# A change to a kernel

A Trainium2 kernel in raw Bass. Each change is traced through the code before it is run; then its result is given, and at the end why.

## The inputs

From the reference program:

~~~python
kernel_name = 'mk_xattn_ffn_d1_seqx_r2_80f759'
_drawn_inputs = setup_inputs
def setup_inputs(seed: int=0):
    np.random.seed(seed)
    _w = jnp.asarray
    def _rec_inputs():
        import jax
        import jax.numpy as jnp
        _rk = jax.random.key(seed)
        x = -0.000125 + 0.9999 * jax.random.normal(jax.random.fold_in(_rk, 1), (8, 100, 512), jnp.float32)
        _lenS = 100 - jax.random.randint(jax.random.fold_in(_rk, 7), (8,), 0, max(1, 100 // 4) + 1, jnp.int32)
        _lenS2 = 722 - jax.random.randint(jax.random.fold_in(_rk, 8), (8,), 0, max(1, 722 // 4) + 1, jnp.int32)
        _ctx_1024P = jax.random.normal(jax.random.fold_in(_rk, 11), (8, 16, 512), jnp.float32)
        _ctx_1024c = jax.random.dirichlet(jax.random.fold_in(_rk, 511), 0.3 * jnp.ones((16,), jnp.float32), (8, 722))
        _ctx_1024t = jnp.einsum('bsk,bkd->bsd', _ctx_1024c, _ctx_1024P)
        _ctx_1024t = _ctx_1024t * jax.lax.rsqrt(jnp.mean(jnp.square(_ctx_1024t)) + 1e-12) * 0.953939
        ctx_1024 = -1.78809e-06 + 0.0312453 * (_ctx_1024t + 0.3 * jax.random.normal(jax.random.fold_in(_rk, 611), (8, 722, 512), jnp.float32))
        return (x, ctx_1024)
    x, ctx_1024 = _rec_inputs()
    def _L0_xattn_setup():
        import jax, jax.numpy as jnp
        import numpy as np
        E, T, H, F = (16, 1024, 512, 2048)
        key = jax.random.key(seed)
        kx, k1, k2, k3 = jax.random.split(key, 4)
        s = 1.0 / np.sqrt(H)
        return {'x': jax.random.normal(kx, (E, T, H), dtype=jnp.float32), 'w1': jax.random.normal(k1, (E, F, H), dtype=jnp.float32) * s, 'v1': jax.random.normal(k2, (E, F, H), dtype=jnp.float32) * s, 'w2': jax.random.normal(k3, (E, F, H), dtype=jnp.float32) * s}
    _L0_xattn_all = _L0_xattn_setup()
    _L0_xattn_in = {k: v for k, v in _L0_xattn_all.items() if k in ()}
    del _L0_xattn_all
    def _L0_ffn_setup():
        import jax, jax.numpy as jnp
        import numpy as np
        B, S, D, F, E = (2, 1024, 512, 1024, 16)
        key = jax.random.key(seed)
        k = jax.random.split(key, 4)
        scale1 = float(np.sqrt(2.0 / D))
        scale2 = float(np.sqrt(2.0 / F))
        return {'h': jax.random.normal(k[0], (B, S, D), dtype=jnp.float32), 'router_w': jax.random.normal(k[1], (D, E), dtype=jnp.float32) * (1.0 / np.sqrt(D)), 'w1': jax.random.normal(k[2], (E, D, F), dtype=jnp.float32) * scale1, 'b1': jnp.zeros((E, F), dtype=jnp.float32), 'w2': jax.random.normal(k[3], (E, F, D), dtype=jnp.float32) * scale2, 'b2': jnp.zeros((E, D), dtype=jnp.float32)}
    _L0_ffn_all = _L0_ffn_setup()
    _L0_ffn_in = {k: v for k, v in _L0_ffn_all.items() if k in ('router_w', 'w1', 'b1', 'w2', 'b2')}
    del _L0_ffn_all
    return {'x': x, 'ctx_1024': ctx_1024, 'L0_ffn_router_w': _L0_ffn_in['router_w'], 'L0_ffn_w1': _L0_ffn_in['w1'], 'L0_ffn_b1': _L0_ffn_in['b1'], 'L0_ffn_w2': _L0_ffn_in['w2'], 'L0_ffn_b2': _L0_ffn_in['b2']}
def setup_inputs(seed=0):
    import zlib
    import numpy as np
    out = dict(_drawn_inputs(seed))
    spreads = {'L0_ffn_b1': (0.0, 0.416), 'L0_ffn_b2': (0.0, 0.407)}
    factors = {}
    for name, (base, spread) in spreads.items():
        noise = np.random.default_rng([zlib.crc32(name.encode()), seed]).standard_normal(out[name].shape)
        drawn = base * np.exp(spread * noise) if base else spread * noise
        out[name] = jnp.asarray(drawn.astype(out[name].dtype))
    for name, factor in factors.items():
        out[name] = (out[name] * factor).astype(out[name].dtype)
    return out
~~~

## The kernel

This version passes the check below. Parts that the changes do not touch are left out, as marked.

~~~python
# ... lines 1 to 4 stand in the diff
F32 = mybir.dt.float32
I32 = mybir.dt.int32
U32 = mybir.dt.uint32
ALU = mybir.AluOpType
ACT = mybir.ActivationFunctionType
AX = mybir.AxisListType
P = 128
NB, T, D, S = 8, 100, 512, 722
E, F = 16, 1024
TOK = NB * T
KD = D // P
KF = F // P
SC = -(-S // P)
CW = [min(P, S - P * c) for c in range(SC)]
# ... lines 19 to 27 stand in the diff
C_ID, C_ONE = 0, P
C_TRI = C_ONE + P
C_EM = C_TRI + T
# ... lines 31 to 55 left out
def build(nc, x, ctx_main, ctx_rest, router, w1, b1, w2, b2, consts, out):
    t_rows = nc.dram_tensor("t_rows", (TOK, D), F32).ap()
    xw_rows = nc.dram_tensor("xw_rows", (2 * TOK, XW), F32).ap()
    xw_by_token = xw_rows.rearrange("(n h) d -> n h d", h=2)
    out_halves = out.rearrange("b t (h d) -> (b t h) d", h=2)
    with ExitStack() as stack:
        def sb(name, shape, dt=F32):
            return stack.enter_context(nc.sbuf_tensor(name, shape, dt))
        def sem(name):
            return stack.enter_context(nc.semaphore(name))
        def sems(name, n):
            return [sem(f"{name}{i}") for i in range(n)]
        W1 = sb("W1", [P, SLOTS, KD, F])
        W2 = sb("W2", [P, SLOTS, KF, D])
# ... lines 70 to 83 stand in the diff
        bn_t, ag_t, ve_t, rs_t = sb("bn_t", [T, 6]), sb("ag_t", [T, 2]), sb("ve_t", [T, 1]), sb("rs_t", [T, 1])
        top, cand, who, gate = sb("top", [T, 1]), sb("cand", [T, E]), sb("who", [T, 1]), sb("gate", [T, 1])
        hot, hot_sum, hot_all = sb("hot", [T, E]), sb("hot_sum", [T, E]), sb("hot_all", [T, NB, E])
        rank_tmp, rank, over = sb("rank_tmp", [T, E]), sb("rank", [T, 1]), sb("over", [T, NTHR])
        quot, quot_all, rest = sb("quot", [T, 1]), sb("quot_all", [T, NB]), sb("rest", [T, 1])
        row_hot = sb("row_hot", [T, NB, BLK])
        cnt_over = ctxT[:, 0, 0:E * NTHR].rearrange("p (e n) -> p e n", e=E)
        before = ctxT[:, 1, 0:E * E].rearrange("p (e n) -> p e n", e=E)
        start_tok = ctxT[0:T, 2, 0:NB * E].rearrange("p (b e) -> p b e", b=NB)
        blk_hot = ctxT[0:T, 3, 0:NB * NCOL].rearrange("p (b n) -> p b n", b=NB)
# ... lines 94 to 113 stand in the diff
        thr = con[:, C_THR:C_THR + NTHR]
        rows64, blks = con[0:T, C_PM:C_PM + BLK], con[0:T, C_BLK:C_BLK + NCOL]
        tok_low = con[0:T, C_TOK:C_TOK + NB]
# ... lines 117 to 134 stand in the diff
            sem(n) for n in ("s_hid", "s_x2", "s_top", "s_cand", "s_who", "s_hot"))
        s_sum, s_rank, s_over, s_quot, s_rest, s_rowhot, s_gate = (
            sem(n) for n in ("s_sum", "s_rank", "s_over", "s_quot", "s_rest", "s_rowhot", "s_gate"))
        s_table, s_blkhot, s_ids, s_g0 = sem("s_table"), sem("s_blkhot"), sem("s_ids"), sem("s_g0")
        s_table2, s_yb_used, s_y_free = sem("s_table2"), sem("s_yb_used"), sem("s_y_free")
        s_apart_v, s_apart_p = sem("s_apart_v"), sem("s_apart_p")
        s_bps, s_hp, s_hTp, s_y = sem("s_bps"), sem("s_hp"), sem("s_hTp"), sem("s_y")
        s_w1_used, s_w2_used = sem("s_w1_used"), sem("s_w2_used")
# ... lines 143 to 231 stand in the diff
                last.then_inc(signal, 1)
            def logits(b):
                pe.wait_ge(s_tT, b + 1)
# ... lines 235 to 293 stand in the diff
            pe.wait_ge(s_blkhot, 1)
            for h in range(2):
                for b in range(NB):
# ... lines 297 to 309 stand in the diff
                    for h in range(2):
                        last = nc.tensor.matmul(p_y[BLK * h:BLK * h + BLK, 0:HD], hT[:, 2 * (c % 4) + c // 4, :],
# ... lines 312 to 321 stand in the diff
                    for h in range(2):
                        last = nc.tensor.matmul(p_h[BLK * h:BLK * h + BLK, :], blkT[:, k, :],
                                                W1[:, slot, k, D * h:D * h + D],
                                                start=(k == 0), stop=(k == KD - 1))
                last.then_inc(s_hp, 1)
                transpose_block(j + 1, s_w1_used if first else None)
                if before_slot is not None:
                    second_layer(j - 1, before_slot)
                pe.wait_ge(s_hc, j + 1)
                for c in range(4):
                    last = nc.tensor.transpose(p_hT[:, P * c:P * c + P], h_pre[:, P * c:P * c + P], ident)
                    if c == 0 and first and before_slot is not None:
# ... lines 334 to 342 stand in the diff
            second_layer(last, (E - 1) % SLOTS)
        @block.scalar
# ... lines 345 to 379 stand in the diff
            gate_tanh(NB - 1)
            def copy_block(j):
                act.wait_ge(s_bps, j + 1)
                nc.scalar.copy(blkT[:, :, :], p_blk[:, :].rearrange("p (k t) -> p k t", k=KD)[:, :, 0:BLK]).then_inc(s_blkT, 1)
# ... lines 384 to 391 left out
        def _(dve):
            def apart():
                dve.sem_inc(s_apart_v, 1)
            def norm(b, src, bn, ag, ve, rs, s_bn, s_ag, s_ve, s_rs, dst, signal):
                nc.vector.bn_stats(bn[:, :], src).then_inc(s_bn, 1)
                dve.wait_ge(s_bn, b + 1)
                apart()
                nc.vector.bn_aggr(ag[:, :], bn[:, :]).then_inc(s_ag, 1)
                dve.wait_ge(s_ag, b + 1)
# ... lines 401 to 409 stand in the diff
                dve.wait_ge(s_top, b + 1)
                nc.vector.scalar_tensor_tensor(out=cand[:, :], in0=p_lg[0:T, 0:E], scalar=top[:, 0:1], in1=e_low,
                                               op0=ALU.is_ge, op1=ALU.mult).then_inc(s_cand, 1)
                dve.wait_ge(s_cand, b + 1)
                nc.vector.tensor_reduce(who[:, :], cand[:, :], AX.X, ALU.min).then_inc(s_who, 1)
                dve.wait_ge(s_who, b + 1)
# ... lines 416 to 422 stand in the diff
                nc.vector.tensor_tensor(hot_sum[:, :], hot_sum[:, :], hot[:, :], ALU.add).then_inc(s_sum, 1)
                dve.wait_ge(s_rank, b + 1)
                nc.vector.tensor_scalar(over[:, :], thr[0:T], rank[:, 0:1], None, ALU.is_le).then_inc(s_over, 1)
                dve.wait_ge(s_over, b + 1)
                nc.vector.tensor_reduce(quot[:, :], over[:, :], AX.X, ALU.add).then_inc(s_quot, 1)
                dve.wait_ge(s_quot, b + 1)
                nc.vector.scalar_tensor_tensor(out=rest[:, :], in0=quot[:, :], scalar=-float(BLK), in1=rank[:, :],
                                               op0=ALU.mult, op1=ALU.add).then_inc(s_rest, 1)
                nc.vector.tensor_scalar(quot_all[:, bass.ds(b, 1)], quot[:, :], 1.0, None, ALU.mult)
                dve.wait_ge(s_rest, b + 1)
# ... lines 433 to 469 stand in the diff
            dve.wait_ge(s_table2, 1)
            nc.vector.tensor_reduce(extra[:, :], cnt_over, AX.X, ALU.add).then_inc(s_table2, 1)
# ... lines 472 to 475 left out
            nc.vector.tensor_reduce(start[:, :], before, AX.X, ALU.add).then_inc(s_table2, 1)
            dve.wait_ge(s_table2, 4)
            nc.vector.tensor_tensor(start[:, :], start[:, :], e_num, ALU.add).then_inc(s_table2, 1)
            dve.wait_ge(s_table2, 5)
            dve.wait_ge(s_rowhot, 2 * NB)
            nc.vector.tensor_tensor(start_tok, hot_all[:, :, :], start[0:T, :].unsqueeze(1).to_broadcast([T, NB, E]),
                                    ALU.mult).then_inc(s_table2, 1)
# ... lines 483 to 487 left out
            nc.vector.tensor_reduce(blk_of[:, :], start_tok, AX.X, ALU.add).then_inc(s_table2, 1)
            dve.wait_ge(s_table2, 7)
            nc.vector.tensor_tensor(blk_of[:, :], blk_of[:, :], quot_all[:, :], ALU.add).then_inc(s_table2, 1)
# ... lines 491 to 498 left out
            nc.vector.tensor_scalar(id_tok[:, :], p_rk[:, 0:NCOL], float(TOK), None, ALU.add).then_inc(s_ids, 1)
            nc.vector.tensor_scalar(id_half[:, :], p_rk[:, 0:NCOL], 2.0, halves, ALU.mult, ALU.add).then_inc(s_ids, 1)
# ... lines 501 to 522 stand in the diff
            last = blocks_of_experts(dve, unit)
            finish(last, (E - 1) % SLOTS)
        @block.gpsimd
        def _(pool):
            def apart():
                pool.sem_inc(s_apart_p, 1)
# ... lines 529 to 598 stand in the diff
    def laid(a, shape, order):
        return np.ascontiguousarray(np.transpose(np.reshape(np.asarray(a), shape), order))
# ... lines 601 to 620 left out
~~~

## The check

Each version is built for the chip and then run in the instruction-level simulator with its race detector on. The run must end, and the outputs must be finite and agree with the reference within bounds. A version can fail by a data race, a semaphore race, a deadlock, NaN or inf, wrong values, a read of memory that it has not written, or a refusal by the build. The simulator fills memory that was never written with NaN and refuses most reads of bytes that still belong to an earlier tile.

## Change 1, to the kernel above

~~~diff
--- before.py
+++ after.py
@@ -1,4 +1,5 @@
 from contextlib import ExitStack
+from itertools import chain
 import numpy as np
 import concourse.bass as bass
 from concourse import mybir
@@ -19,9 +20,10 @@
 SA = 3 * P
 BLK = 64
 MAXB = E - 1 + -(-(TOK - E + 1) // BLK)
-NCOL = MAXB + 1
+NCOL = MAXB + 2
 NTHR = TOK // BLK
-SLOTS = 4
+SLOTS = 3
+RING = 3
 HD = D // 2
 XW = HD + 1
 EPS = 1e-5
@@ -70,14 +72,14 @@
         con = sb("con", [P, C_ALL])
         rw = sb("rw", [P, KD, E])
         b1s = sb("b1s", [P, E, KF])
-        xin = sb("xin", [T, 2, D])
-        work = sb("work", [P, 2 * SC * D])
+        xin = sb("xin", [T, RING, D])
+        work = sb("work", [P, RING * SC * D])
         ctxT = sb("ctxT", [P, KD, S])
         xn = sb("xn", [T, D])
         xnT = sb("xnT", [P, KD, T])
         hid = sb("hid", [T, S])
         hidT = sb("hidT", [P, SC, T])
-        xw = sb("xw", [T, 2, 2, XW])
+        xw = sb("xw", [T, RING, 2, XW])
         tn = sb("tn", [T, D])
         tT = sb("tT", [P, KD, T])
         bn_x, ag_x, ve_x, rs_x = sb("bn_x", [T, 6]), sb("ag_x", [T, 2]), sb("ve_x", [T, 1]), sb("rs_x", [T, 1])
@@ -94,20 +96,22 @@
         extra, start, blk_of = sb("extra", [P, E]), sb("start", [P, E]), sb("blk_of", [T, NB])
         ends = sb("ends", [P, E + 1], I32)
         id_tok, id_half = sb("id_tok", [P, NCOL], U32), sb("id_half", [P, NCOL], U32)
-        at_t, at_x, at_out = sb("at_t", [P, 1], U32), sb("at_x", [P, 1], U32), sb("at_out", [P, 1], U32)
-        cxs = [work[:, SC * D * i:SC * D * (i + 1)].rearrange("p (c d) -> p c d", c=SC) for i in range(2)]
+        at_t, at_x, at_out = ([sb(f"{n}{i}", [P, 1], U32) for i in range(2)] for n in ("at_t", "at_x", "at_out"))
+        cxs = [work[:, SC * D * i:SC * D * (i + 1)].rearrange("p (c d) -> p c d", c=SC) for i in range(RING)]
         used = [0]
         def part2(n):
             used[0] += n
-            assert used[0] <= 2 * SC * D
+            assert used[0] <= RING * SC * D
             return work[:, used[0] - n:used[0]]
-        g_t = part2(D)
-        g_x = part2(XW)
+        g_t = [part2(D) for _ in range(2)]
+        g_x2 = part2(2 * XW)
+        g_x = [g_x2[:, XW * i:XW * i + XW] for i in range(2)]
         blkT = part2(KD * BLK).rearrange("p (k t) -> p k t", k=KD)
         h_pre = part2(D)
         hT = part2(KF * BLK).rearrange("p (c t) -> p c t", c=KF)
         y_b = part2(HD)
-        y_out = part2(HD)
+        y_out2 = part2(2 * HD)
+        y_out = [y_out2[:, HD * i:HD * i + HD] for i in range(2)]
         b2s = part2(SLOTS * HD).rearrange("p (s d) -> p s d", s=SLOTS)
         ident, ones = con[:, C_ID:C_ID + P], con[:, C_ONE:C_ONE + P]
         tri, e_low = con[0:T, C_TRI:C_TRI + T], con[0:T, C_EM:C_EM + E]
@@ -117,18 +121,20 @@
         e_before = con[:, C_LT:C_LT + E * E].rearrange("p (e n) -> p e n", e=E)
         e_num, halves, neg_half = con[:, C_E:C_E + E], con[:, C_HALF:C_HALF + 1], con[0:T, C_NH:C_NH + 1]
         bank = [stack.enter_context(nc.psum_tensor(f"bank{i}", [P, 512], F32)) for i in range(8)]
-        p_xa, p_xb, p_t, p_att, p_lg, p_rk = bank[0], bank[1], bank[2], bank[5], bank[6], bank[7]
-        p_c = bank[3:5]
+        p_xa, p_xb, p_t, p_att, p_lg = bank[0], bank[1], bank[2], bank[6], bank[7]
+        p_rk = p_lg[:, 64:128]
+        p_c = bank[3:6]
         p_h, p_hT, p_blk, p_y = bank[0], bank[1], bank[2], bank[5]
         s_con, s_out0 = sem("s_con"), sem("s_out0")
-        s_x, s_ctx = sems("s_x", 2), sems("s_ctx", 2)
+        s_x, s_ctx = sems("s_x_in", RING), sems("s_ctx", RING)
         s_w1, s_w2, s_b2 = sems("s_w1", SLOTS), sems("s_w2", SLOTS), sems("s_b2", SLOTS)
-        s_trow, s_xwrow = sem("s_trow"), sems("s_xwrow", 2)
+        s_trow, s_xwrow = sem("s_trow"), sems("s_xwrow", RING)
         s_x1ps, s_tps, s_cps, s_lgps = sem("s_x1ps"), sem("s_tps"), sem("s_cps"), sem("s_lgps")
         s_hps, s_xnps, s_att, s_rkps = sem("s_hps"), sem("s_xnps"), sem("s_att"), sem("s_rkps")
         s_cntps, s_idps = sem("s_cntps"), sem("s_idps")
-        s_gelu, s_tT, s_ctxT, s_hidT = sem("s_gelu"), sem("s_tT"), sem("s_ctxT"), sem("s_hidT")
+        s_gelu, s_tT, s_ctxA, s_hidT = sem("s_gelu"), sem("s_tT"), sem("s_ctxA"), sem("s_hidT")
         s_tanh, s_xnT = sem("s_tanh"), sem("s_xnT")
+        s_ctxD = sem("s_ctxD")
         s_bnx, s_agx, s_vex, s_rsx, s_xn = (sem(n) for n in ("s_bnx", "s_agx", "s_vex", "s_rsx", "s_xn"))
         s_bnt, s_agt, s_vet, s_rst, s_t = (sem(n) for n in ("s_bnt", "s_agt", "s_vet", "s_rst", "s_t"))
         s_hid, s_x2, s_top, s_cand, s_who, s_hot = (
@@ -143,89 +149,93 @@
         s_blkT, s_act = sem("s_blkT"), sem("s_act")
         s_hc, s_hb, s_yb, s_yo = sem("s_hc"), sem("s_hb"), sem("s_yb"), sem("s_yo")
         s_at_t, s_at_x, s_at_out = sem("s_at_t"), sem("s_at_x"), sem("s_at_out")
-        s_gt, s_gx, s_done = sem("s_gt"), sem("s_gx"), sem("s_done")
+        s_gt, s_gx, s_done = sems("s_gt", 2), sem("s_gx"), sem("s_done")
         block = stack.enter_context(nc.Block())
         def batches(eng, step):
-            step(0, 0, True, False)
-            with eng.Fori(0, (NB - 2) // 2) as i:
-                for u in range(2):
-                    step(2 * i + (1 + u), (1 + u) % 2, False, False)
-            step(NB - 1, (NB - 1) % 2, False, True)
+            step(0, 0, 0, True, False)
+            with eng.Fori(0, (NB - 2) // RING) as i:
+                for u in range(RING):
+                    step(RING * i + (1 + u), i + (1 + u) // RING, (1 + u) % RING, False, False)
+            step(NB - 1, (NB - 1) // RING, (NB - 1) % RING, False, True)
         def last_block(eng):
             return eng.value_load(ends[0:1, E:E + 1], min_val=E - 1, max_val=MAXB - 1)
         def blocks_of_experts(eng, unit):
-            def rest_of(e, slot, first, end):
+            def rest_of(e, rnd, slot, first, end):
                 with eng.If(end > first + 1):
                     with eng.Fori(first + 1, end) as j:
-                        unit(j, e, slot, slot, False)
-            def expert(e, slot):
+                        unit(j, e, rnd, slot, slot, False)
+            def expert(e, rnd, slot):
                 first = eng.value_load(ends[0:1, bass.ds(e - 1, 1)], min_val=1, max_val=MAXB - 1)
                 end = eng.value_load(ends[0:1, bass.ds(e, 1)], min_val=2, max_val=MAXB)
-                unit(first, e, slot, (slot - 1) % SLOTS, True)
-                rest_of(e, slot, first, end)
+                unit(first, e, rnd, slot, (slot - 1) % SLOTS, True)
+                rest_of(e, rnd, slot, first, end)
             end = eng.value_load(ends[0:1, 0:1], min_val=1, max_val=MAXB - E + 1)
-            unit(0, 0, 0, None, True)
-            rest_of(0, 0, 0, end)
+            unit(0, 0, 0, 0, None, True)
+            rest_of(0, 0, 0, 0, end)
             with eng.Fori(0, (E - 1) // SLOTS) as g:
                 for s in range(SLOTS):
-                    expert(SLOTS * g + (1 + s), (1 + s) % SLOTS)
-            for e in range(1 + SLOTS * ((E - 1) // SLOTS), E):
-                expert(e, e % SLOTS)
+                    expert(SLOTS * g + (1 + s), g + (1 + s) // SLOTS, (1 + s) % SLOTS)
+            assert (E - 1) % SLOTS == 0
             return last_block(eng)
         @block.sync
         def _(sp):
             def load_batch(b):
-                sp.dma_start(xin[:, b % 2, :], x[b]).then_inc(s_x[b % 2], 16)
-                sp.dma_start(cxs[b % 2][:, 0:SC - 1, :], ctx_main[b]).then_inc(s_ctx[b % 2], 16)
-                sp.dma_start(cxs[b % 2][0:CW[-1], SC - 1, :], ctx_rest[b]).then_inc(s_ctx[b % 2], 16)
+                r = b % RING
+                sp.dma_start(xin[:, r, :], x[b]).then_inc(s_x[r], 16)
+                sp.dma_start(cxs[r][:, 0:SC - 1, :], ctx_main[b]).then_inc(s_ctx[r], 16)
+                sp.dma_start(cxs[r][0:CW[-1], SC - 1, :], ctx_rest[b]).then_inc(s_ctx[r], 16)
+            def load_half(dst, src, signal):
+                n = dst.shape[1] // 2
+                for h in range(2):
+                    sp.dma_start(dst[:, n * h:n * h + n], src[:, n * h:n * h + n]).then_inc(signal, 16)
             load_batch(0)
             sp.dma_start(con[:, :], consts).then_inc(s_con, 16)
             sp.dma_start(rw[:, :, :], router).then_inc(s_con, 16)
             sp.dma_start(b1s[:, :, :], b1).then_inc(s_con, 16)
             load_batch(1)
+            load_batch(2)
             for b in range(NB):
-                if b % 2 == 0:
-                    sp.dma_start(W1[:, b // 2], w1[b // 2]).then_inc(s_w1[b // 2], 16)
-                else:
-                    sp.dma_start(W2[:, b // 2], w2[b // 2]).then_inc(s_w2[b // 2], 16)
-                if b + 2 < NB:
+                if b // 2 < SLOTS:
+                    W, w, signal = (W1, w1, s_w1) if b % 2 == 0 else (W2, w2, s_w2)
+                    load_half(W[:, b // 2], w[b // 2], signal[b // 2])
+                sp.wait_ge(s_t, b + 1)
+                sp.dma_start(t_rows[T * b:T * b + T, :], tn[:, :]).then_inc(s_trow, 16)
+                if b + RING < NB:
                     sp.wait_ge(s_att, b + 1)
                     sp.wait_ge(s_x2, b + 1)
-                    load_batch(b + 2)
-                sp.wait_ge(s_t, b + 1)
-                sp.dma_start(t_rows[T * b:T * b + T, :], tn[:, :]).then_inc(s_trow, 16)
+                    load_batch(b + RING)
                 sp.wait_ge(s_gate, b + 1)
-                sp.dma_start(xw_by_token[T * b:T * b + T], xw[:, b % 2]).then_inc(s_xwrow[b % 2], 16)
+                sp.dma_start(xw_by_token[T * b:T * b + T], xw[:, b % RING]).then_inc(s_xwrow[b % RING], 16)
             sp.wait_ge(s_att, NB)
             for s in range(SLOTS):
                 for h in range(2):
                     sp.dma_start(b2s[BLK * h:BLK * h + BLK, s], b2[s, h].partition_broadcast(BLK)
                                  ).then_inc(s_b2[s], 16)
+            def load_expert(e, rnd, s):
+                one = bass.ds(e, 1)
+                sp.wait_ge(s_w1_used, e - 1)
+                load_half(W1[:, s], w1[one].rearrange("o p k f -> (o p) k f"), s_w1[s])
+                sp.wait_ge(s_w2_used, e - 2)
+                sp.wait_ge(s_w1[s], 32 * rnd + 16)
+                load_half(W2[:, s], w2[one].rearrange("o p k f -> (o p) k f"), s_w2[s])
+                sp.wait_ge(s_yb_used, e - 2)
+                for h in range(2):
+                    sp.dma_start(b2s[BLK * h:BLK * h + BLK, s], b2[one, h].partition_broadcast(BLK)
+                                 ).then_inc(s_b2[s], 16)
             with sp.Fori(1, E // SLOTS) as g:
                 for s in range(SLOTS):
-                    e = SLOTS * g + s
-                    sp.wait_ge(s_w1_used, e - 2)
-                    sp.dma_start(W1[:, s], w1[bass.ds(e, 1)].rearrange("o p k f -> (o p) k f")
-                                 ).then_inc(s_w1[s], 16)
-                    sp.wait_ge(s_w2_used, e - 3)
-                    sp.dma_start(W2[:, s], w2[bass.ds(e, 1)].rearrange("o p k f -> (o p) k f")
-                                 ).then_inc(s_w2[s], 16)
-                    sp.wait_ge(s_yb_used, e - 3)
-                    for h in range(2):
-                        sp.dma_start(b2s[BLK * h:BLK * h + BLK, s],
-                                     b2[bass.ds(e, 1), h].partition_broadcast(BLK)
-                                     ).then_inc(s_b2[s], 16)
+                    load_expert(SLOTS * g + s, g, s)
+            load_expert(E - 1, E // SLOTS, 0)
         @block.tensor
         def _(pe):
-            def transpose_context(b, par, groups):
-                for c in groups:
-                    if not (isinstance(b, int) and b == 0 and c < 2):
-                        pe.wait_ge(s_ctxT, 6 * b + (c - 1))
-                    for k in range(KD):
-                        last = nc.tensor.transpose(p_c[c % 2][:, P * k:P * k + CW[c]],
-                                                   cxs[par][0:CW[c], c, P * k:P * k + P],
-                                                   ident[0:CW[c], 0:CW[c]])
-                    last.then_inc(s_cps, 1)
+            def context_transposes(place, c):
+                for k in range(KD):
+                    last = nc.tensor.transpose(p_c[c % 3][:, P * k:P * k + CW[c]],
+                                               cxs[place][0:CW[c], c, P * k:P * k + P],
+                                               ident[0:CW[c], 0:CW[c]])
+                    if k == KD - 1:
+                        last.then_inc(s_cps, 1)
+                    yield
             def transpose_rows(src, signal):
                 for k in range(KD):
                     last = nc.tensor.transpose(p_t[:, T * k:T * k + T], src[:, P * k:P * k + P], ident[0:T, 0:T])
@@ -235,59 +245,93 @@
                 for k in range(KD):
                     last = nc.tensor.matmul(p_lg[0:T, 0:E], tT[:, k, :], rw[:, k, :],
                                             start=(k == 0), stop=(k == KD - 1))
-                last.then_inc(s_lgps, 1)
+                    if k == KD - 1:
+                        last.then_inc(s_lgps, 1)
+                    yield
             def ranks(b):
                 pe.wait_ge(s_hot, b + 1)
                 pe.wait_ge(s_sum, b + 1)
                 nc.tensor.matmul(p_rk[0:T, 0:E], tri, hot[:, :], start=True, stop=False)
                 nc.tensor.matmul(p_rk[0:T, 0:E], ones[0:T, 0:T], hot_sum[:, :],
                                  start=False, stop=True).then_inc(s_rkps, 1)
-            def step(b, par, first, last_batch):
-                nxt = (par + 1) % 2
-                pe.wait_ge(s_ctxT, 6 * b + 6)
+                yield
+            def run(*work):
+                for w in work:
+                    for _ in w:
+                        pass
+            def step(b, rnd, place, first, last_batch):
+                nxt = (place + 1) % RING
+                pe.wait_ge(s_ctxD, b + 1)
+                pe.wait_ge(s_ctxA, 5 * b + 5)
                 pe.wait_ge(s_xnT, b + 1)
                 if not first:
                     pe.wait_ge(s_hidT, b)
-                for dst, lo, hi in ((p_xa, 0, SA), (p_xb, SA, S)):
+                if not last_batch:
+                    pe.wait_ge(s_ctx[nxt], 32 * (rnd + (place + 1) // RING) + 32)
+                    small = chain(*(context_transposes(nxt, c) for c in range(3)))
+                else:
+                    small = iter(())
+                for i, (dst, lo, hi) in enumerate(((p_xa, 0, SA), (p_xb, SA, S))):
                     for k in range(KD):
                         last = nc.tensor.matmul(dst[0:T, 0:hi - lo], xnT[:, k, :], ctxT[:, k, lo:hi],
                                                 start=(k == 0), stop=(k == KD - 1))
-                last.then_inc(s_x1ps, 1)
+                        if i == 1 and k == KD - 1:
+                            last.then_inc(s_x1ps, 1)
+                        next(small, None)
+                        if k % 2:
+                            next(small, None)
+                run(small)
                 if not first:
                     pe.wait_ge(s_t, b)
                     transpose_rows(tn, s_tps)
                 if not last_batch:
-                    pe.wait_ge(s_ctx[nxt], 16 * b + (48 - 16 * nxt))
-                    transpose_context(b + 1, nxt, range(0, SC // 2))
-                if not first:
-                    logits(b - 1)
+                    pe.wait_ge(s_ctxD, b + 2)
+                    run(context_transposes(nxt, 3))
                 pe.wait_ge(s_hid, b + 1)
                 for c in range(SC):
                     last = nc.tensor.transpose((p_xa if c < 3 else p_xb)[0:CW[c], T * (c % 3):T * (c % 3) + T],
                                                hid[:, P * c:P * c + CW[c]], ident[0:T, 0:T])
                 last.then_inc(s_hps, 1)
                 if not last_batch:
-                    transpose_context(b + 1, nxt, range(SC // 2, SC))
-                if not first:
-                    ranks(b - 1)
-                if not last_batch:
+                    pe.wait_ge(s_ctxA, 5 * b + 6)
+                    run(context_transposes(nxt, 4))
                     pe.wait_ge(s_xn, b + 2)
+                    if not first:
+                        pe.wait_ge(s_tT, b)
                     transpose_rows(xn, s_xnps)
                 pe.wait_ge(s_hidT, b + 1)
+                if not last_batch:
+                    pe.wait_ge(s_ctxA, 5 * b + 7)
+                early = [iter(()) if first else logits(b - 1), iter(()) if last_batch else context_transposes(nxt, 5)]
                 for c in range(SC):
-                    last = nc.tensor.matmul(p_att[0:T, :], hidT[0:CW[c], c, :], cxs[par][0:CW[c], c, :],
+                    last = nc.tensor.matmul(p_att[0:T, :], hidT[0:CW[c], c, :], cxs[place][0:CW[c], c, :],
                                             start=(c == 0), stop=(c == SC - 1))
-                last.then_inc(s_att, 1)
+                    if c == SC - 1:
+                        last.then_inc(s_att, 1)
+                    if c < 2:
+                        next(early[0], None)
+                        next(early[0], None)
+                    elif c < 4:
+                        next(early[1], None)
+                        next(early[1], None)
+                    elif c == 4 and not first:
+                        run(early[0], ranks(b - 1))
+                run(*early)
             pe.wait_ge(s_con, 48)
             pe.wait_ge(s_ctx[0], 32)
-            transpose_context(0, 0, range(SC))
+            for c in range(SC):
+                if c == 3:
+                    pe.wait_ge(s_ctxD, 1)
+                if c > 3:
+                    pe.wait_ge(s_ctxA, c - 3)
+                run(context_transposes(0, c))
             pe.wait_ge(s_xn, 1)
             transpose_rows(xn, s_xnps)
             batches(pe, step)
             pe.wait_ge(s_t, NB)
             transpose_rows(tn, s_tps)
-            logits(NB - 1)
-            ranks(NB - 1)
+            run(logits(NB - 1))
+            run(ranks(NB - 1))
             pe.wait_ge(s_sum, NB + 1)
             nc.tensor.matmul(p_lg[:, 0:E], ones[0:T, :], hot_sum[:, :], start=True, stop=True
                              ).then_inc(s_cntps, 1)
@@ -297,13 +341,22 @@
                     last = nc.tensor.matmul(p_rk[BLK * h:BLK * h + BLK, 0:NCOL], row_hot[:, b, :], blk_hot[:, b, :],
                                             start=(b == 0), stop=(b == NB - 1))
             last.then_inc(s_idps, 1)
-            def transpose_block(j, used_sem=None):
-                pe.wait_ge(s_gt, 16 * j + 16)
+            def transpose_from(j, par, used_sem):
+                buf = g_t[par]
+                pe.wait_ge(s_gt[par], 8 * j + (16 - 8 * par))
                 for k in range(KD):
-                    last = nc.tensor.transpose(p_blk[:, P * k:P * k + P], g_t[:, P * k:P * k + P], ident)
+                    last = nc.tensor.transpose(p_blk[:, P * k:P * k + P], buf[:, P * k:P * k + P], ident)
                     if k == 0 and used_sem is not None:
                         last.then_inc(used_sem, 1)
                 last.then_inc(s_bps, 1)
+            def transpose_block(j, used_sem=None):
+                if isinstance(j, int):
+                    transpose_from(j, j % 2, used_sem)
+                else:
+                    with pe.If(pe.snap(j % 2) > 0):
+                        transpose_from(j, 1, used_sem)
+                    with pe.Else():
+                        transpose_from(j, 0, used_sem)
             def second_layer(j, slot):
                 pe.wait_ge(s_act, j + 1)
                 for c in range(KF):
@@ -312,10 +365,10 @@
                                                 W2[:, slot, c, HD * h:HD * h + HD],
                                                 start=(c == 0), stop=(c == KF - 1))
                 last.then_inc(s_y, 1)
-            def unit(j, e, slot, before_slot, first):
+            def unit(j, e, rnd, slot, before_slot, first):
                 pe.wait_ge(s_blkT, j + 1)
                 if first:
-                    pe.wait_ge(s_w1[slot], loads(e, slot))
+                    pe.wait_ge(s_w1[slot], 32 * rnd + 32)
                 if before_slot is not None:
                     pe.wait_ge(s_hc, j)
                 for k in range(KD):
@@ -334,9 +387,7 @@
                         last.then_inc(s_w2_used, 1)
                 last.then_inc(s_hTp, 1)
                 if first:
-                    pe.wait_ge(s_w2[slot], loads(e, slot))
-            def loads(e, slot):
-                return 4 * e + (16 - 4 * slot)
+                    pe.wait_ge(s_w2[slot], 32 * rnd + 32)
             pe.wait_ge(s_table, 1)
             transpose_block(0)
             last = blocks_of_experts(pe, unit)
@@ -345,35 +396,37 @@
         def _(act):
             def copy_context(b, groups):
                 for c in groups:
-                    act.wait_ge(s_cps, 6 * b + (c + 1))
+                    act.wait_ge(s_cps, SC * b + (c + 1))
                     nc.scalar.copy(ctxT[:, :, P * c:P * c + CW[c]],
-                                   p_c[c % 2][:, :].rearrange("p (k f) -> p k f", k=KD)[:, :, 0:CW[c]]
-                                   ).then_inc(s_ctxT, 1)
+                                   p_c[c % 3][:, :].rearrange("p (k f) -> p k f", k=KD)[:, :, 0:CW[c]]
+                                   ).then_inc(s_ctxA, 1)
             def copy_rows(dst, wait, signal, b):
                 act.wait_ge(wait, b + 1)
                 nc.scalar.copy(dst[:, :, :], p_t[:, 0:KD * T].rearrange("p (k t) -> p k t", k=KD)).then_inc(signal, 1)
             def gate_tanh(b):
                 act.wait_ge(s_top, b + 1)
                 nc.scalar.activation(gate[:, :], top[:, :], ACT.Tanh, scale=0.5).then_inc(s_tanh, 1)
-            def step(b, par, first, last_batch):
+            def step(b, rnd, place, first, last_batch):
                 act.wait_ge(s_x1ps, b + 1)
-                nc.scalar.activation(hid[:, 0:SA], p_xa[0:T, 0:SA], ACT.Gelu_apprx_tanh)
+                nc.scalar.activation(hid[:, 0:SA], p_xa[0:T, 0:SA], ACT.Gelu_apprx_tanh).then_inc(s_gelu, 1)
                 nc.scalar.activation(hid[:, SA:S], p_xb[0:T, 0:S - SA], ACT.Gelu_apprx_tanh).then_inc(s_gelu, 1)
+                if not last_batch:
+                    copy_context(b + 1, (1, 2))
                 if not first:
                     copy_rows(tT, s_tps, s_tT, b - 1)
                 if not last_batch:
-                    copy_context(b + 1, range(0, SC // 2))
+                    copy_context(b + 1, (3,))
                 act.wait_ge(s_hps, b + 1)
                 nc.scalar.copy(hidT[:, 0:3, :], p_xa[:, 0:3 * T].rearrange("p (c t) -> p c t", c=3))
                 nc.scalar.copy(hidT[:, 3:5, :], p_xb[:, 0:2 * T].rearrange("p (c t) -> p c t", c=2))
                 nc.scalar.copy(hidT[0:CW[5], 5, :], p_xb[0:CW[5], 2 * T:3 * T]).then_inc(s_hidT, 1)
                 if not last_batch:
-                    copy_context(b + 1, range(SC // 2, SC))
+                    copy_context(b + 1, (4,))
+                    copy_rows(xnT, s_xnps, s_xnT, b + 1)
+                    copy_context(b + 1, (5,))
                 if not first:
                     gate_tanh(b - 1)
-                if not last_batch:
-                    copy_rows(xnT, s_xnps, s_xnT, b + 1)
-            copy_context(0, range(SC))
+            copy_context(0, range(1, SC))
             copy_rows(xnT, s_xnps, s_xnT, 0)
             batches(act, step)
             copy_rows(tT, s_tps, s_tT, NB - 1)
@@ -401,9 +454,9 @@
                 nc.vector.tensor_scalar(ve[:, :], ag[:, 1:2], EPS, None, ALU.add).then_inc(s_ve, 1)
                 dve.wait_ge(s_rs, b + 1)
                 nc.vector.tensor_scalar(dst, src, ag[:, 0:1], rs[:, 0:1], ALU.subtract, ALU.mult).then_inc(signal, 1)
-            def norm_x(b, par, loads):
-                dve.wait_ge(s_x[par], loads)
-                norm(b, xin[:, par, :], bn_x, ag_x, ve_x, rs_x, s_bnx, s_agx, s_vex, s_rsx, xn[:, :], s_xn)
+            def norm_x(b, rnd, place):
+                dve.wait_ge(s_x[place], 16 * rnd + 16)
+                norm(b, xin[:, place, :], bn_x, ag_x, ve_x, rs_x, s_bnx, s_agx, s_vex, s_rsx, xn[:, :], s_xn)
             def route(b):
                 dve.wait_ge(s_lgps, b + 1)
                 nc.vector.tensor_reduce(top[:, :], p_lg[0:T, 0:E], AX.X, ALU.max).then_inc(s_top, 1)
@@ -416,7 +469,7 @@
                 nc.vector.tensor_scalar(hot[:, :], e_low, who[:, 0:1], None, ALU.is_equal).then_inc(s_hot, 1)
                 here = hot_all[:, bass.ds(b, 1), :].rearrange("p o e -> p (o e)")
                 nc.vector.tensor_scalar(here, e_low, who[:, 0:1], None, ALU.is_equal).then_inc(s_rowhot, 1)
-            def place(b, par):
+            def rank_and_gate(b, place):
                 dve.wait_ge(s_rkps, b + 1)
                 nc.vector.tensor_tensor_reduce(rank_tmp[:, :], p_rk[0:T, 0:E], hot[:, :], 1.0, 0.0,
                                                ALU.mult, ALU.add, rank[:, :]).then_inc(s_rank, 1)
@@ -433,37 +486,42 @@
                 here = row_hot[:, bass.ds(b, 1), :].rearrange("p o n -> p (o n)")
                 nc.vector.tensor_scalar(here, rows64, rest[:, 0:1], None, ALU.is_equal).then_inc(s_rowhot, 1)
                 dve.wait_ge(s_tanh, b + 1)
-                nc.vector.tensor_scalar(xw[:, par, 0, HD:XW], gate[:, :], 0.5, 0.5, ALU.mult, ALU.add)
-                nc.vector.tensor_scalar(xw[:, par, 1, HD:XW], gate[:, :], 0.5, 0.5, ALU.mult, ALU.add
+                nc.vector.tensor_scalar(xw[:, place, 0, HD:XW], gate[:, :], 0.5, 0.5, ALU.mult, ALU.add)
+                nc.vector.tensor_scalar(xw[:, place, 1, HD:XW], gate[:, :], 0.5, 0.5, ALU.mult, ALU.add
                                         ).then_inc(s_gate, 1)
-            def step(b, par, first, last_batch):
-                nxt = (par + 1) % 2
-                dve.wait_ge(s_gelu, b + 1)
+            def copy_context(b):
+                dve.wait_ge(s_cps, SC * b + 1)
+                nc.vector.tensor_copy(ctxT[:, :, 0:P], p_c[0][:, :].rearrange("p (k f) -> p k f", k=KD)
+                                      ).then_inc(s_ctxD, 1)
+            def step(b, rnd, place, first, last_batch):
+                if not last_batch:
+                    dve.wait_ge(s_xnps, b + 1)
+                    norm_x(b + 1, rnd + (place + 1) // RING, (place + 1) % RING)
+                    dve.wait_ge(s_x1ps, b + 1)
+                    copy_context(b + 1)
+                dve.wait_ge(s_gelu, 2 * b + 1)
                 nc.vector.tensor_tensor(hid[:, 0:SA], hid[:, 0:SA], p_xa[0:T, 0:SA], ALU.mult)
+                dve.wait_ge(s_gelu, 2 * b + 2)
                 nc.vector.tensor_tensor(hid[:, SA:S], hid[:, SA:S], p_xb[0:T, 0:S - SA], ALU.mult).then_inc(s_hid, 1)
                 if not first:
                     route(b - 1)
-                if not last_batch:
-                    norm_x(b + 1, nxt, pair_loads(b + 1, nxt))
-                if not first:
-                    place(b - 1, nxt)
+                    rank_and_gate(b - 1, (place - 1) % RING)
                 dve.wait_ge(s_att, b + 1)
-                dve.wait_ge(s_xwrow[par], pair_loads(b, par))
-                x2 = xw[:, par, :, 0:HD]
-                nc.vector.tensor_tensor(x2, xin[:, par, :].rearrange("p (h d) -> p h d", h=2),
+                dve.wait_ge(s_xwrow[place], 16 * rnd + 16)
+                x2 = xw[:, place, :, 0:HD]
+                nc.vector.tensor_tensor(x2, xin[:, place, :].rearrange("p (h d) -> p h d", h=2),
                                         p_att[0:T, :].rearrange("p (h d) -> p h d", h=2), ALU.add).then_inc(s_x2, 1)
                 dve.wait_ge(s_x2, b + 1)
                 dve.wait_ge(s_trow, 16 * b + 16)
                 norm(b, x2, bn_t, ag_t, ve_t, rs_t, s_bnt, s_agt, s_vet, s_rst,
                      tn[:, :].rearrange("p (h d) -> p h d", h=2), s_t)
-            def pair_loads(b, par):
-                return 8 * b + (16 - 8 * par)
             nc.vector.memset(hot_sum[:, :], 0.0).then_inc(s_sum, 1)
             dve.wait_ge(s_con, 48)
-            norm_x(0, 0, 16)
+            norm_x(0, 0, 0)
+            copy_context(0)
             batches(dve, step)
             route(NB - 1)
-            place(NB - 1, (NB - 1) % 2)
+            rank_and_gate(NB - 1, (NB - 1) % RING)
             dve.wait_ge(s_cntps, 1)
             nc.vector.tensor_tensor(cnt_over, p_lg[:, 0:E].unsqueeze(2).to_broadcast([P, E, NTHR]),
                                     thr.unsqueeze(1).to_broadcast([P, E, NTHR]), ALU.is_gt).then_inc(s_table2, 1)
@@ -501,22 +559,26 @@
             def finish(j, slot):
                 dve.wait_ge(s_y, j + 1)
                 nc.vector.tensor_tensor(y_b, p_y[:, 0:HD], b2s[:, slot], ALU.add).then_inc(s_yb, 1)
-                dve.wait_ge(s_yb, j + 1)
+                odd = dve.snap(j % 2) if not isinstance(j, int) else j % 2
+                xg = g_x2[:, bass.ds(odd * XW, HD)]
+                gates = g_x2[:, bass.ds(odd * XW + HD, 1)]
+                yo = y_out2[:, bass.ds(odd * HD, HD)]
                 dve.wait_ge(s_gx, 16 * j + 16)
                 dve.wait_ge(s_y_free, j + 1)
-                nc.vector.scalar_tensor_tensor(out=y_out, in0=y_b, scalar=g_x[:, HD:XW], in1=g_x[:, 0:HD],
+                dve.wait_ge(s_yb, j + 1)
+                nc.vector.scalar_tensor_tensor(out=yo, in0=y_b, scalar=gates, in1=xg,
                                                op0=ALU.mult, op1=ALU.add).then_inc(s_yo, 1)
-            def unit(j, e, slot, before_slot, first):
+            def unit(j, e, rnd, slot, before_slot, first):
                 dve.wait_ge(s_hp, j + 1)
                 nc.vector.tensor_copy(h_pre, p_h[:, :]).then_inc(s_hc, 1)
                 if before_slot is not None:
                     finish(j - 1, before_slot)
                     if first:
                         dve.sem_inc(s_yb_used, 1)
+                bias = b1s[:, bass.ds(e, 1), :].rearrange("p o c -> p (o c)").unsqueeze(2).to_broadcast([P, KF, BLK])
                 if first:
-                    dve.wait_ge(s_b2[slot], 8 * e + (32 - 8 * slot))
+                    dve.wait_ge(s_b2[slot], 32 * rnd + 32)
                 dve.wait_ge(s_hTp, j + 1)
-                bias = b1s[:, bass.ds(e, 1), :].rearrange("p o c -> p (o c)").unsqueeze(2).to_broadcast([P, KF, BLK])
                 nc.vector.tensor_tensor(hT[:, :, :], p_hT[:, :].rearrange("p (c t) -> p c t", c=KF), bias, ALU.add
                                         ).then_inc(s_hb, 1)
             dve.wait_ge(s_table, 1)
@@ -529,70 +591,90 @@
             def inverse_root(b, ve, rs, s_ve, s_rs):
                 pool.wait_ge(s_ve, b + 1)
                 nc.gpsimd.tensor_tensor(rs[:, :], ve[:, :], neg_half, ALU.pow).then_inc(s_rs, 1)
-            def step(b, par, first, last_batch):
+            def step(b, rnd, place, first, last_batch):
                 if not last_batch:
                     inverse_root(b + 1, ve_x, rs_x, s_vex, s_rsx)
                 inverse_root(b, ve_t, rs_t, s_vet, s_rst)
             pool.sem_inc(s_trow, 16)
-            pool.sem_inc(s_xwrow[0], 16)
-            pool.sem_inc(s_xwrow[1], 16)
+            for r in range(RING):
+                pool.sem_inc(s_xwrow[r], 16)
             bound_t, bound_x = pool.to_reg(TOK - 1), pool.to_reg(2 * TOK - 1)
             pool.wait_ge(s_con, 48)
             inverse_root(0, ve_x, rs_x, s_vex, s_rsx)
             batches(pool, step)
-            def gather_t(j, column):
-                nc.gpsimd.tensor_copy(at_t[:, :], id_tok[:, column]).then_inc(s_at_t, 1)
+            def column(j):
+                return slice(j, j + 1) if isinstance(j, int) else bass.ds(j, 1)
+            def gather_t(j, par):
+                nc.gpsimd.tensor_copy(at_t[par][:, :], id_tok[:, column(j)]).then_inc(s_at_t, 1)
                 pool.wait_ge(s_at_t, j + 1)
                 apart()
-                nc.gpsimd.indirect_dma_start(g_t[0:BLK], None, t_rows, bass.IndirectOffsetOnAxis(ap=at_t[0:BLK, :], axis=0),
-                                             bounds_check=bound_t, oob_is_err=False).then_inc(s_gt, 16)
-            def gather_x(j, column):
-                nc.gpsimd.tensor_copy(at_x[:, :], id_half[:, column]).then_inc(s_at_x, 1)
+                nc.gpsimd.indirect_dma_start(g_t[par][0:BLK], None, t_rows,
+                                             bass.IndirectOffsetOnAxis(ap=at_t[par][0:BLK, :], axis=0),
+                                             bounds_check=bound_t, oob_is_err=False).then_inc(s_gt[par], 16)
+            def gather_x(j, par):
+                nc.gpsimd.tensor_copy(at_x[par][:, :], id_half[:, column(j)]).then_inc(s_at_x, 1)
                 pool.wait_ge(s_at_x, j + 1)
                 apart()
-                nc.gpsimd.indirect_dma_start(g_x, None, xw_rows, bass.IndirectOffsetOnAxis(ap=at_x[:, :], axis=0),
+                nc.gpsimd.indirect_dma_start(g_x[par], None, xw_rows,
+                                             bass.IndirectOffsetOnAxis(ap=at_x[par][:, :], axis=0),
                                              bounds_check=bound_x, oob_is_err=False).then_inc(s_gx, 16)
-            def scatter(j, column):
-                nc.gpsimd.tensor_copy(at_out[:, :], id_half[:, column]).then_inc(s_at_out, 1)
+            def scatter(j, par):
+                nc.gpsimd.tensor_copy(at_out[par][:, :], id_half[:, column(j)]).then_inc(s_at_out, 1)
                 pool.wait_ge(s_at_out, j + 1)
                 pool.wait_ge(s_yo, j + 1)
                 apart()
-                nc.gpsimd.indirect_dma_start(out_halves, bass.IndirectOffsetOnAxis(ap=at_out[:, :], axis=0), y_out,
-                                             None, bounds_check=bound_x, oob_is_err=False).then_inc(s_done, 16)
+                nc.gpsimd.indirect_dma_start(out_halves, bass.IndirectOffsetOnAxis(ap=at_out[par][:, :], axis=0),
+                                             y_out[par], None, bounds_check=bound_x, oob_is_err=False
+                                             ).then_inc(s_done, 16)
             pool.wait_ge(s_idps, 1)
-            nc.gpsimd.memset(g_t, 0.0).then_inc(s_g0, 1)
-            nc.gpsimd.memset(g_x, 0.0).then_inc(s_g0, 1)
+            for g in (*g_t, g_x2):
+                nc.gpsimd.memset(g, 0.0).then_inc(s_g0, 1)
             pool.wait_ge(s_trow, 16 * NB + 16)
-            for p in range(2):
-                pool.wait_ge(s_xwrow[p], 8 * NB + 16)
             pool.wait_ge(s_ids, 2)
-            pool.wait_ge(s_g0, 2)
+            pool.wait_ge(s_g0, 3)
+            gather_t(0, 0)
+            gather_t(1, 1)
+            for r in range(RING):
+                pool.wait_ge(s_xwrow[r], 16 * (1 + len(range(r, NB, RING))))
+            gather_x(0, 0)
             last = last_block(pool)
-            gather_t(0, slice(0, 1))
-            gather_x(0, slice(0, 1))
-            pool.wait_ge(s_gt, 16)
-            pool.wait_ge(s_bps, 1)
-            gather_t(1, slice(1, 2))
-            pool.sem_inc(s_y_free, 1)
-            def step2(j):
+            def block_step(j, par, scatters=True):
                 pool.wait_ge(s_bps, j + 1)
                 apart()
-                gather_t(j + 1, bass.ds(j + 1, 1))
-                if not isinstance(j, int):
-                    pool.wait_ge(s_done, 16 * (j - 1))
-                pool.sem_inc(s_y_free, 1)
-                scatter(j - 1, slice(0, 1) if isinstance(j, int) else bass.ds(j - 1, 1))
-                pool.wait_ge(s_gx, 16 * j)
+                gather_t(j + 2, par)
+                if scatters:
+                    if not isinstance(j, int):
+                        pool.wait_ge(s_done, 16 * (j - 1))
+                    pool.sem_inc(s_y_free, 1)
+                    scatter(j - 1, 1 - par)
+                pool.wait_ge(s_gx, 16 * j + 16)
                 apart()
-                gather_x(j, bass.ds(j, 1))
-            step2(1)
+                gather_x(j + 1, 1 - par)
+            pool.sem_inc(s_y_free, 1)
+            block_step(0, 0, scatters=False)
+            block_step(1, 1)
             with pool.Fori(2, last + 1) as j:
-                step2(j)
+                with pool.If(pool.snap(j % 2) > 0):
+                    block_step(j, 1)
+                with pool.Else():
+                    block_step(j, 0)
             pool.wait_ge(s_done, 16 * last)
-            pool.sem_inc(s_y_free, 1)
-            scatter(last, bass.ds(last, 1))
+            apart()
+            with pool.If(pool.snap(last % 2) > 0):
+                scatter(last, 1)
+            with pool.Else():
+                scatter(last, 0)
             pool.wait_ge(s_done, 16 * last + 16)
-            pool.wait_ge(s_gt, 16 * last + 32)
+            apart()
+            with pool.If(pool.snap(last % 2) > 0):
+                for par in range(2):
+                    pool.wait_ge(s_gt[par], 8 * last + 24)
+                pool.sem_inc(s_apart_p, 1)
+            with pool.Else():
+                pool.wait_ge(s_gt[0], 8 * last + 32)
+                pool.wait_ge(s_gt[1], 8 * last + 16)
+                pool.sem_inc(s_apart_p, 1)
+            pool.wait_ge(s_gx, 16 * last + 32)
 def kernel(x, ctx_1024, L0_ffn_router_w, L0_ffn_w1, L0_ffn_b1, L0_ffn_w2, L0_ffn_b2):
     import concourse.bacc as bacc
     from concourse.bass_utils import run_bass_kernel_spmd
~~~

### Trace

1. Hunks in order.
   - Constants: `NCOL = MAXB + 2`, `SLOTS = 3`, `RING = 3`.
   - Buffers: `xin`, `work`, `xw` get three places; `at_*`, `g_t`, `g_x`, `y_out` are doubled.
   - PSUM: `p_c = bank[3:6]`, `p_att` bank 6, `p_lg` bank 7, `p_rk = p_lg[:, 64:128]`.
   - Semaphores: `s_ctxT` becomes `s_ctxA` and `s_ctxD`; `s_gt` becomes two.
   - `batches` and `blocks_of_experts` carry `rnd`.
   - SP: loads in halves, `load_expert` with a new wait.
   - PE: context transposes interleaved, parity branches. ACT: chunks 1 to 5 only. DVE: chunk 0, earlier `norm_x`, parity offsets in `finish`. Pool: `gather_t` two blocks ahead, `gather_x` one.

2. Space. Per partition, W1 and W2 fall by 32 KiB, `work` grows by 12 KiB, `xin` by 2 KiB, `xw` by 2056 bytes. The total shrinks. `part2` takes 1024+514+256+512+512+256+512+768 = 4354 of 9216 elements.

3. Columns. `MAXB` = 15 + 13 = 28, so `NCOL` = 30. `last` is at most 27, and `gather_t(last+2)` reads column 29, the final one. `p_rk` has 64 columns, and `blk_hot` takes 240 of 722. All fit.

4. Batch counters. Trips give b=1 (rnd 0, place 1), b=2 (0, 2), b=3 (1, 0), b=6 (2, 0), b=7 (2, 1). Two trips of three cover 1 to 6. `s_x` waits 16*rnd+16 and `s_ctx` waits 32*rnd+32, which are whole loads. Load b+3 follows `sp.wait_ge(s_att, b + 1)` and `s_x2`, so the place is free and its earlier increments are finished.

5. Context banks. Could PE overwrite an unread chunk?
   - Chunks 0 to 2 of b+1 follow `s_ctxD` b+1 and `s_ctxA` 5b+5, which count every copy of batch b.
   - Chunk 3 (bank 3) waits `s_ctxD` b+2. Chunk 4 waits `s_ctxA` 5b+6, chunk 1's copy. Chunk 5 waits 5b+7, chunk 2's.
   - The interleave calls `next(small)` 12 times for 12 transposes.
   - `ctxT` is overwritten by DVE and ACT only after `s_x1ps` b+1.
   In the prologue, chunks 4 and 5 wait for `s_ctxA` 1 and 2.

6. Does a middle step hang? DVE needs `s_xnps` b+1, from the previous step, then chunk 0 and `s_x1ps`. ACT does the gelus, chunks 1 and 2, tT, chunk 3. PE produces chunk 3 before it waits for `s_hid`, then `s_hps`, chunk 4, the xn transpose, and chunk 5 within the attention group. ACT's order (hidT, 4, xnT, 5, tanh) agrees. `ranks(b-1)` needs `s_hot`, whose route needs only logits from c=0 and 1. The chain ends. `p_t` is guarded by `s_tT` and `s_xnT`.

7. Bank 7 now holds logits and ranks. `ranks` waits `s_hot`, after both DVE reads of `p_lg`. The next logits follow `s_t`, which is after the rank read. For the final count matmul, `s_sum` NB+1 comes from an add behind the rank read on DVE, whose queue is strict FIFO. The logits group is closed before the rank group's start clears bits; the Trainium skill's PSUM page says a first matmul clears the whole bank's bits in its quadrants, and no open group is there. `p_att` is in bank 6.

8. The hid halves: DVE waits `s_gelu` 2b+1 and reads bank 0 while ACT reads bank 1. The banks differ.

9. Pool, blocks. Tested with j = 0, 1, 2.
   - `gather_t(j+2)` follows `s_bps` j+1, so `g_t[par]` has been read. Waits 8j+16 (even) and 8j+8 (odd) are whole gathers on separate semaphores.
   - `gather_x(j+1)` reuses the buffer of j-1; `scatter(j-1)` has waited `s_yo` j first.
   - `y_out`: `s_y_free` 3 is given at j=2 after `s_done` 16, and `finish(2)` asks for 3. At the end it is last+1, as asked.
   - `s_gx` has one gather in flight, by `pool.wait_ge(s_gx, 16 * j + 16)`.
   - Ending: `s_gt` totals for last+3 gathers are 8*last+24 each if odd, 32 and 16 if even; `s_gx` is 16*last+32. All match.
   The first gathers follow `s_g0` 3, `s_ids` 2 and the whole `s_trow` count.

10. Expert slots. Expert e enters the slot of e-3. `s_w1_used` rises in e-2's first unit, giving e-1, so e-3's W1 is done; `s_w2_used` and `s_yb_used` need e-2. SP's experts are 3 to 14 and then 15 with rnd 5, slot 0; PE's g=4, s=2 gives rnd 5, slot 0. Final waits are 32*rnd+32, both halves.

11. The new wait in `load_expert`. `load_half(W1[:, s], ...)` issues two DMAs, each `.then_inc(signal, 16)` on `s_w1[s]`, with nothing between them. Behind the wait for `s_w2_used` comes `sp.wait_ge(s_w1[s], 32 * rnd + 16)`. For e=3, s=0, rnd=1: the count stands at 32, both halves are in flight, and the wait asks for 48. Which increments bring 48?
   - Half 0 alone, half 1 alone, or engine counts from both. The Trainium skill's DMA page states that completion is not FIFO per issuing engine, and that two DMAs in flight on one semaphore let a wait pass on the other's counts.
   - Does an earlier line order the halves? `s_w1_used` precedes both, and `s_w2_used` concerns another buffer. None does.
   - Is any data guarded by the wait? W2's slot is guarded by `s_w2_used`, and PE uses 32*rnd+32, so no weight is read early. The wait only paces the queue.
   It is nevertheless a wait that two unordered increments can meet, and every reload from expert 3 on runs it.

12. Other DMA semaphores: `s_con` is awaited at 48 of 48, `s_b2` at both halves; `s_trow`, `s_xwrow` and `s_done` have one DMA in flight between waits. No other partial count of concurrent DMAs exists.

13. Dynamic names: `snap(j % 2)` with `If`/`Else` and `bass.ds(odd * XW, HD)` keep offsets within `g_x2`, ending at 514. Each branch increments once. Whether the builder accepts `%` and `pe.Else()` is not shown by the printed lines.

14. Weighing. Ring counts, banks, block parity and slot reuse close. The remaining fault is step 11: the half-load wait on `s_w1[s]` is ambiguous on every schedule, though harmless to data. The forecast is a semaphore race at the first reload, expert 3. The doubt is whether the detector takes two DMAs of one SP queue as ordered, in which case the version would pass.

Verdict before the run: it fails with a semaphore race (chance of passing: 42 in 100).

### Result

The version failed with a semaphore race.

~~~text
SemaphoreRace: SP (I-168) waits for semaphore $108 s_w10 >= 48, which can be met by SP (I-154) (incremented it to 48) and also by SP (I-159) (incremented it to 64): on hardware the wait may pass after either.
~~~

## Trying a fix

Step 11 found this. Semaphore `s_w10` is `s_w1[0]`. Its wait for 48 is `32 * rnd + 16` with `rnd` 1, and I-154 and I-159 are the unordered W1 halves. The repair must count both; waiting for 64 still holds W2 behind W1.

~~~diff
--- before.py
+++ after.py
@@ -217,5 +217,5 @@
                 load_half(W1[:, s], w1[one].rearrange("o p k f -> (o p) k f"), s_w1[s])
                 sp.wait_ge(s_w2_used, e - 2)
-                sp.wait_ge(s_w1[s], 32 * rnd + 16)
+                sp.wait_ge(s_w1[s], 32 * rnd + 32)
                 load_half(W2[:, s], w2[one].rearrange("o p k f -> (o p) k f"), s_w2[s])
                 sp.wait_ge(s_yb_used, e - 2)
~~~

For every reload the wait now equals the sum of all W1 halves issued into that slot, so neither half can be left out. The next load of the slot is issued behind this wait on SP. No deadlock arises, since both halves are already issued. W2 starts after the whole of W1 instead of one half. No space or count changes; the remaining risk is a hidden fault in the large rewrite of banks and block parity. Chance of passing: 83 in 100.

The patched version passed the check.

The run confirms the wait for `32 * rnd + 32` in build and simulator; the patched version was not run on a chip. The ambiguity is gone, but with more order than needed: W2's load loses its overlap with W1's second half. "The repair must count both" is false: a semaphore of its own for the first half would also make the wait unambiguous and keep that overlap.

## Why change 1 failed

The deciding rule is in the message: a wait that either of two increments can meet is refused. Where a wait counts increments of DMAs that the waiter does not yet know complete, an increment that it does not count is safe only when it is ordered after the wait or after the increments that it counts; the second half was ordered after neither.

Before the change W1 was loaded with one DMA and SP had no such wait. By the code the new wait guarded no bytes, so only the checker objects; a chip was not run.

The trace in hindsight. The forecast was right, and step 11 decided it. Recounted and standing: 4354 of 9216 elements, column 29 of 30, 12 interleaved transposes, experts 3 to 14 and then 15, and the closing gather counts.

The result settles the doubt of step 14: the checker does not take the semaphore increments of these two DMAs of one SP queue as ordered. The patched version, which differs only in the count of that wait, also settles for the build and simulator the parity branches and `%` left open in step 13. The trace named no second fault, and none showed.

To carry over. When several increments reach one semaphore, such as those of one DMA split into several, check each wait on it for a count that only part of them supply, even where the wait merely paces a queue and guards no data. Where it counts increments of DMAs that the waiter does not yet know complete, such a wait is sound only if every increment that it does not count is ordered after the wait or after the increments that it counts.
